# Biased multi-head attention, then gated three-expert causal attention, with layer norms

A Trainium2 kernel in raw Bass, and a series of changes to it. Each change is traced through the code, then its result is given.

The kernel handles 128 sequences in 32 groups of four, and every engine walks the same step list `BODY`, with stage "B" one group behind stage "A". Stage "A" normalises `x`, attends with 12 heads under the bias `adj` and adds the projection to the residual; stage "B" normalises again, convolves one query, attends with three gated experts under a causal mask and adds its own projection. TensorE writes into a ring of five PSUM banks for "A" and three for "B"; ScalarE and VectorE empty them into SBUF, GpSimd scales and normalises, and the sync queue moves data in and out. The operands of "qk", "v" and "proj" are split into a high and a low part in float32r, and several buffers, such as `S` and `yT_hi`, alternate by `b % 2`. The order comes from semaphores such as `products`, `evacuated` and `hi_ready`, whose wait values `count` computes from the group number.

## The inputs

The reference program's inputs, by name, type and shape:

~~~text
x: float32 [128, 128, 384]
adj: float32 [128, 128, 128]
L0_gnn_Wq: float32 [384, 384]
L0_gnn_Wk: float32 [384, 384]
L0_gnn_Wv: float32 [384, 384]
L0_gnn_bv: float32 [384]
L0_gnn_Wo: float32 [384, 384]
L0_gnn_bo: float32 [384]
L0_ffn_Wqk: float32 [384, 768]
L0_ffn_bqk: float32 [768]
L0_ffn_Wv: float32 [3, 384, 128]
L0_ffn_bv: float32 [3, 128]
L0_ffn_conv_w: float32 [128, 1, 3]
L0_ffn_conv_b: float32 [128]
L0_ffn_glob: float32 [4, 128]
L0_ffn_pos_bias: float32 [64, 64]
L0_ffn_Wg1: float32 [384, 32]
L0_ffn_bg1: float32 [32]
L0_ffn_Wg2: float32 [32, 3]
L0_ffn_bg2: float32 [3]
L0_ffn_Wp: float32 [384, 384]
L0_ffn_bp: float32 [384]
~~~

## The kernel

This version passes the check below.

~~~python
from contextlib import ExitStack
import concourse.bass as bass
from concourse import mybir
P = 128
ALU = mybir.AluOpType
ACT = mybir.ActivationFunctionType
AXX = mybir.AxisListType.X
F32 = mybir.dt.float32
F32R = mybir.dt.float32r
NB, T, C = 128, 128, 384
GB = 4
NG = NB // GB
KC = C // P
NH, HD = 12, 32
HPC = P // HD
SLOT = [(h % HPC) * KC + h // HPC for h in range(NH)]
NE = 3
GH = 32
VG = C + GH
EPS = 1e-5
A_SCALE = float(C) ** -0.5
B_SCALE = float(P) ** -0.5
MASKED = 1.0e30
A_RING, B_RING = 5, 3
def heads_scores(b):
    return [("A", "score", b, j) for j in range(HPC)]
def heads_out(b):
    return [("A", "turn", b, c) for c in range(KC)] + [("A", "mix", b, 0)]
BODY = (
    [("A", "hT", c, 0) for c in range(KC)]
    + [("A", "res", 0, 0), ("B", "res", 0, 0)]
    + [("A", "qk", m, 0) for m in range(2 * KC)]
    + [("A", "v", 0, 0)] + heads_scores(0) + [("A", "v", 1, 0)] + heads_scores(1)
    + [("A", "v", 2, 0), ("A", "v", 3, 0), ("A", "norm", 0, 0)]
    + [("B", "hT", c, 0) for c in range(KC)]
    + [("B", "qk", 0, 0), ("B", "qk", 1, 0), ("A", "norm", 1, 0), ("B", "qk", 2, 0)]
    + heads_out(0) + heads_scores(2)
    + [("B", "qk", 3, 0), ("B", "conv", 0, 0), ("B", "qk", 4, 0)]
    + heads_out(1) + heads_scores(3)
    + [("A", "adj", 0, 0), ("B", "qk", 5, 0), ("A", "norm", 2, 0), ("A", "proj", 0, 0)]
    + [("B", "v", 0, 0), ("A", "ln2", 0, 0), ("B", "v", 1, 0), ("A", "norm", 3, 0)]
    + [("A", "proj", 1, 0), ("B", "v", 2, 0), ("B", "v", 3, 0), ("B", "gate", 0, 0), ("A", "ln2", 1, 0)]
    + heads_out(2)
    + [("B", "score", 0, 0), ("B", "score", 1, 0), ("B", "gate", 1, 0), ("A", "proj", 2, 0)]
    + heads_out(3)
    + [("B", "gate", 2, 0), ("A", "ln2", 2, 0)]
    + [("A", "proj", 3, 0), ("B", "norm", 0, 0), ("B", "norm", 1, 0), ("A", "ln1", 0, 0)]
    + [("B", "turn", 0, 0), ("B", "mix", 0, 0), ("B", "score", 2, 0), ("A", "ln2", 3, 0)]
    + [("B", "turn", 1, 0), ("B", "mix", 1, 0), ("B", "score", 3, 0)]
    + [("B", "proj", 0, 0), ("B", "norm", 2, 0), ("B", "proj", 1, 0), ("B", "norm", 3, 0)]
    + [("B", "turn", 2, 0), ("B", "mix", 2, 0), ("B", "turn", 3, 0), ("B", "mix", 3, 0)]
    + [("B", "proj", 2, 0), ("B", "proj", 3, 0)]
)
EVAC = {"hT": "dve", "qk": "act", "v": "dve", "score": "dve", "turn": "act", "mix": "dve", "proj": "dve"}
JOBS = {s: [x for x in BODY if x[0] == s and x[1] in EVAC] for s in "AB"}
RING = {"A": A_RING, "B": B_RING}
EVACS = {(s, e): sum(EVAC[x[1]] == e for x in JOBS[s]) for s in "AB" for e in ("act", "dve")}
GATE_LINKS = 18
def count(group, per_group, k):
    if isinstance(group, int):
        return group * per_group + k
    i, off = group
    v = i if per_group == 1 else i * per_group
    k += off * per_group
    return v + k if k else v
def static_zero(group):
    return isinstance(group, int) and group == 0
def build(nc, x, adj, wq, wk, wv, wo, a_bv, a_bo, wqk, bqk, wv2, wg1, wp, b_bv, bg1, wg2, bg2, b_bp,
          conv_w, conv_b, out):
    with ExitStack() as ctx:
        def sb(name, shape, dt=F32):
            return ctx.enter_context(nc.sbuf_tensor(name, shape, dt))
        def sem(name):
            return ctx.enter_context(nc.semaphore(name))
        bank = {s: [ctx.enter_context(nc.psum_tensor(f"{s}_bank{k}", [P, 512], F32)) for k in range(RING[s])]
                for s in "AB"}
        def parts(name, n):
            return sb(f"{name}_hi", [P, KC, n], F32R), sb(f"{name}_lo", [P, KC, n], F32R)
        WQ, WK, WV, WO = (parts(n, C) for n in ("wq", "wk", "wv", "wo"))
        WQ2, WK2, WP = (parts(n, C) for n in ("wq2", "wk2", "wp"))
        WV2 = parts("wv2g", VG)
        ident = sb("ident", [P, P])
        later = sb("later", [P, P])
        half = sb("half", [P, GB])
        bv_row = sb("bv_row", [P, C])
        bo_row = sb("bo_row", [P, C])
        bvg_row = sb("bvg_row", [P, VG])
        bp_row = sb("bp_row", [P, C])
        bg2_row = sb("bg2_row", [P, NE])
        wg2_row = sb("wg2_row", [P, NE, GH])
        bqk_col = sb("bqk_col", [P, 2 * KC])
        bq_neg = sb("bq_neg", [P, KC])
        conv_in = sb("conv_in", [P, 4])
        conv_neg = sb("conv_neg", [P, 4])
        conv_b0 = sb("conv_b0", [P, 1])
        xin = sb("xin", [P, GB, C])
        xres = sb("xres", [P, GB, C])
        h1 = sb("h1", [P, GB, C])
        hT_hi = sb("hT_hi", [P, KC, GB * T], F32R)
        hT_lo = sb("hT_lo", [P, KC, GB * T], F32R)
        qT = sb("qT", [P, KC, GB * T])
        kT = sb("kT", [P, KC, GB * T])
        V = sb("V", [P, GB, C])
        S = [sb(f"S{k}", [P, NH, T]) for k in range(2)]
        PT = [sb(f"PT{k}", [P, HPC * T]) for k in range(KC)]
        oT_hi = [sb(f"oT_hi{k}", [P, KC, T], F32R) for k in range(2)]
        oT_lo = [sb(f"oT_lo{k}", [P, KC, T], F32R) for k in range(2)]
        adj2 = sb("adj2", [P, GB, T])
        bn1 = sb("bn1", [P, GB, 6])
        mv1 = sb("mv1", [P, GB, 2])
        ve1 = sb("ve1", [P, GB])
        rstd1 = sb("rstd1", [P, GB])
        smin = [sb(f"smin{k}", [P, NH]) for k in range(2)]
        smax = [sb(f"smax{k}", [P, NH]) for k in range(2)]
        ssum = [sb(f"ssum{k}", [P, NH]) for k in range(2)]
        live = [sb(f"live{k}", [P, NH]) for k in range(2)]
        live2 = [sb(f"live2{k}", [P, NH]) for k in range(2)]
        rinv = [sb(f"rinv{k}", [P, NH]) for k in range(2)]
        rowf = [sb(f"rowf{k}", [P, NH]) for k in range(2)]
        x1 = sb("x1", [P, GB, C])
        x1res = sb("x1res", [P, GB, C])
        h2 = sb("h2", [P, GB, C])
        q2 = sb("q2", [P, KC, GB * T])
        k2 = sb("k2", [P, KC, GB * T])
        q2raw = sb("q2raw", [P, GB * T])
        V2 = sb("V2", [P, GB, VG])
        S2 = [sb(f"S2{k}", [P, NE, T]) for k in range(2)]
        PT2 = [sb(f"PT2{k}", [P, NE * T]) for k in range(2)]
        yT_hi = [sb(f"yT_hi{k}", [P, KC, T], F32R) for k in range(2)]
        yT_lo = [sb(f"yT_lo{k}", [P, KC, T], F32R) for k in range(2)]
        bn2 = sb("bn2", [P, GB, 6])
        mv2 = sb("mv2", [P, GB, 2])
        ve2 = sb("ve2", [P, GB])
        rstd2 = sb("rstd2", [P, GB])
        s2min = [sb(f"s2min{k}", [P, NE]) for k in range(2)]
        s2sum = [sb(f"s2sum{k}", [P, NE]) for k in range(2)]
        r2inv = [sb(f"r2inv{k}", [P, NE]) for k in range(2)]
        row2f = [sb(f"row2f{k}", [P, NE]) for k in range(2)]
        g_hid = sb("g_hid", [P, GB, GH])
        g_prod = q2raw[:, 0:NE * GB * GH].rearrange("p (e b n) -> p e b n", e=NE, b=GB)
        g_tmp = [sb(f"g_tmp{k}", [P, NE, GB]) for k in range(9)]
        g_col = [sb(f"g_col{k}", [P, GB]) for k in range(7)]
        g_w = sb("g_w", [P, NE, GB])
        products = {"A": sem("a_products"), "B": sem("b_products")}
        evacuated = {(s, e): sem(f"{s.lower()}_{e}_evacuated") for s in "AB" for e in ("act", "dve")}
        hi_ready = {"A": sem("a_hi_ready"), "B": sem("b_hi_ready")}
        consts_loaded, raw_loaded = sem("consts_loaded"), sem("raw_loaded")
        consts_built, consts_zeroed = sem("consts_built"), sem("consts_zeroed")
        w_hi, w_lo, bias_scaled = sem("w_hi"), sem("w_lo"), sem("bias_scaled")
        x_loaded, adj_loaded, adj_scaled, stored = sem("x_loaded"), sem("adj_loaded"), sem("adj_scaled"), sem("stored")
        stats1, moments1, vareps1, rstd1_done, h1_ready = (sem(n) for n in (
            "stats1", "moments1", "vareps1", "rstd1_done", "h1_ready"))
        stats2, moments2, vareps2, rstd2_done, h2_ready = (sem(n) for n in (
            "stats2", "moments2", "vareps2", "rstd2_done", "h2_ready"))
        xres_ready, x1res_ready = sem("xres_ready"), sem("x1res_ready")
        biased, exped, guard, row_factor, normed = (sem(n) for n in (
            "biased", "exped", "guard", "row_factor", "normed"))
        raw_query, conv_step, exped2, sums_inverted2, row_factor2, normed2 = (sem(n) for n in (
            "raw_query", "conv_step", "exped2", "sums_inverted2", "row_factor2", "normed2"))
        gate_step, gate_exp = sem("gate_step"), sem("gate_exp")
        def index(step):
            return JOBS[step[0]].index(step)
        def bank_of(step):
            return bank[step[0]][index(step) % RING[step[0]]]
        def wait_products(eng, step, g):
            eng.wait_ge(products[step[0]], count(g, len(JOBS[step[0]]), index(step) + 1))
        def wait_evacuated(eng, step, g):
            s, e = step[0], EVAC[step[1]]
            n = sum(EVAC[x[1]] == e for x in JOBS[s][:index(step) + 1])
            eng.wait_ge(evacuated[s, e], count(g, EVACS[s, e], n))
        def wait_bank(eng, step, g):
            s, j = step[0], index(step) - RING[step[0]]
            if j < 0:
                if static_zero(g):
                    return
                g = g - 1 if isinstance(g, int) else (g[0], g[1] - 1)
                j += -(-len(JOBS[s]) // RING[s]) * RING[s]
                if j >= len(JOBS[s]):
                    j -= RING[s]
            wait_evacuated(eng, JOBS[s][j], g)
        def apart(eng):
            eng.wait_ge(consts_built, 1)
        def following(g):
            return g + 1 if isinstance(g, int) else (g[0], g[1] + 1)
        def groups(eng, do):
            for step in BODY:
                if step[0] == "A":
                    do(step, 0, False)
            for step in BODY:
                do(step, 1 if step[0] == "A" else 0, False)
            with eng.Fori(0, NG - 3) as i:
                for step in BODY:
                    do(step, (i, 2) if step[0] == "A" else (i, 1), False)
            for step in BODY:
                do(step, NG - 1 if step[0] == "A" else NG - 2, True)
            for step in BODY:
                if step[0] == "B":
                    do(step, NG - 1, True)
        def dram_group(t, g):
            if isinstance(g, int):
                return t[g * GB:(g + 1) * GB].rearrange("b t c -> t b c")
            i, off = g
            return t[bass.ds((i + off) * GB if off else i * GB, GB)].rearrange("b t c -> t b c")
        raw = [(wq, WQ, S[0], C), (wk, WK, S[1], C), (wv, WV, q2, C), (wo, WO, k2, C),
               (wqk[:, :, 0:C], WQ2, x1, C), (wqk[:, :, C:2 * C], WK2, x1res, C), (wp, WP, h2, C)]
        def staged(t, n):
            flat = t[:].rearrange("p a b -> p (a b)")
            return flat[:, 0:KC * n].rearrange("p (c n) -> p c n", c=KC)
        rows = [(a_bv, bv_row[:]), (a_bo, bo_row[:]), (b_bv, bvg_row[:, 0:C]), (bg1, bvg_row[:, C:VG]),
                (b_bp, bp_row[:]), (bg2, bg2_row[:])]
        block = ctx.enter_context(nc.Block())
        @block.sync
        def _(sp):
            sp.dma_start(xin[:], dram_group(x, 0)).then_inc(x_loaded, 16)
            sp.dma_start(adj2[:], dram_group(adj, 0)).then_inc(adj_loaded, 16)
            for src, _, stage, n in raw:
                sp.dma_start(staged(stage, n), src).then_inc(raw_loaded, 16)
            v2_raw = staged(V2, VG)
            sp.dma_start(v2_raw[:, :, 0:C], wv2).then_inc(raw_loaded, 16)
            sp.dma_start(v2_raw[:, :, C:VG], wg1).then_inc(raw_loaded, 16)
            for src, dst in rows:
                sp.dma_start(dst, src.unsqueeze(0).broadcast_to([P, dst.shape[1]])).then_inc(consts_loaded, 16)
            sp.dma_start(wg2_row[:], wg2.unsqueeze(0).broadcast_to([P, NE, GH])).then_inc(consts_loaded, 16)
            sp.dma_start(bqk_col[:], bqk).then_inc(consts_loaded, 16)
            sp.dma_start(conv_in[:, 0:3], conv_w).then_inc(consts_loaded, 16)
            sp.dma_start(conv_in[:, 3:4], conv_b).then_inc(consts_loaded, 16)
            def do(step, g, last):
                stage, kind, b, _ = step
                if (stage, kind) == ("A", "res") and not last:
                    sp.wait_ge(xres_ready, count(g, 1, 1))
                    sp.dma_start(xin[:], dram_group(x, following(g))).then_inc(x_loaded, 16)
                if (stage, kind) == ("A", "adj") and not last:
                    wait_evacuated(sp, ("A", "score", GB - 1, HPC - 1), g)
                    sp.dma_start(adj2[:], dram_group(adj, following(g))).then_inc(adj_loaded, 16)
                if (stage, kind) == ("B", "proj"):
                    wait_evacuated(sp, step, g)
                    if isinstance(g, int):
                        dst = out[g * GB + b]
                    else:
                        dst = out[bass.ds(g[0] * GB + (g[1] * GB + b), 1)].rearrange("b t c -> (b t) c")
                    sp.dma_start(dst, x1res[:, b, :]).then_inc(stored, 16)
            groups(sp, do)
            sp.wait_ge(stored, 16 * NB)
        @block.tensor
        def _(pe):
            pe.wait_ge(w_lo, 8)
            pe.wait_ge(consts_built, 1)
            def three_pass(dst, left, right):
                pairs = [(0, 0), (0, 1), (1, 0)]
                for c in range(KC):
                    for n, (a, b) in enumerate(pairs):
                        mm = nc.tensor.matmul(dst, left(c)[a], right(c)[b], start=(c == 0 and n == 0),
                                              stop=(c == KC - 1 and n == 2))
                return mm
            def tok(b):
                return slice(b * T, (b + 1) * T)
            def do(step, g, last):
                stage, kind, b, c = step
                if kind not in EVAC:
                    return
                A = stage == "A"
                wait_bank(pe, step, g)
                dst = bank_of(step)
                if kind == "hT":
                    if b == 0:
                        if A:
                            pe.wait_ge(h1_ready, count(g, 1, 1))
                        else:
                            pe.wait_ge(h2_ready, count(g, GB, GB))
                    h = h1 if A else h2
                    for n in range(GB):
                        mm = nc.tensor.transpose(dst[:, tok(n)], h[:, n, b * P:(b + 1) * P], ident[:])
                elif kind == "qk":
                    if b == 0:
                        wait_evacuated(pe, (stage, "hT", KC - 1, 0), g)
                    W = ((WQ, WK) if A else (WQ2, WK2))[b // KC]
                    m = b % KC
                    mm = three_pass(dst[:, :], lambda c: [w[:, c, m * P:(m + 1) * P] for w in W],
                                    lambda c: [h[:, c, :] for h in (hT_hi, hT_lo)])
                elif kind == "v":
                    W, n = (WV, C) if A else (WV2, VG)
                    mm = three_pass(dst[:, 0:n], lambda c: [h[:, c, tok(b)] for h in (hT_hi, hT_lo)],
                                    lambda c: [w[:, c, :] for w in W])
                elif kind == "score" and A:
                    if b == 0:
                        wait_evacuated(pe, ("A", "qk", 2 * KC - 1, 0), g)
                    r = slice(c * HD, (c + 1) * HD)
                    for k in range(KC):
                        mm = nc.tensor.matmul(dst[:, tok(k)], qT[r, k, tok(b)], kT[r, k, tok(b)],
                                              start=True, stop=True)
                elif kind == "score":
                    if b == 0:
                        wait_evacuated(pe, ("B", "qk", 2 * KC - 1, 0), g)
                        pe.wait_ge(conv_step, count(g, 2, 2))
                    for e in range(NE):
                        mm = nc.tensor.matmul(dst[:, tok(e)], q2[:, e, tok(b)], k2[:, e, tok(b)],
                                              start=True, stop=True)
                elif kind == "turn" and A:
                    pe.wait_ge(normed, count(g, GB * KC, b * KC + c + 1))
                    for j in range(HPC):
                        mm = nc.tensor.transpose(dst[:, tok(j)], S[b % 2][:, c * HPC + j, :], ident[:])
                elif kind == "turn":
                    pe.wait_ge(normed2, count(g, GB, b + 1))
                    for e in range(NE):
                        mm = nc.tensor.transpose(dst[:, tok(e)], S2[b % 2][:, e, :], ident[:])
                elif kind == "mix" and A:
                    wait_evacuated(pe, ("A", "v", b, 0), g)
                    wait_evacuated(pe, ("A", "turn", b, KC - 1), g)
                    for k in range(KC):
                        for j in range(HPC):
                            h = k * HPC + j
                            mm = nc.tensor.matmul(dst[j * HD:(j + 1) * HD, tok(k)], V[:, b, h * HD:(h + 1) * HD],
                                                  PT[SLOT[h] // HPC][:, tok(SLOT[h] % HPC)],
                                                  start=True, stop=True)
                elif kind == "mix":
                    wait_evacuated(pe, ("B", "v", b, 0), g)
                    wait_evacuated(pe, ("B", "turn", b, 0), g)
                    for e in range(NE):
                        mm = nc.tensor.matmul(dst[:, tok(e)], V2[:, b, e * P:(e + 1) * P], PT2[b % 2][:, tok(e)],
                                              start=True, stop=True)
                elif kind == "proj":
                    wait_evacuated(pe, (stage, "mix", b, 0), g)
                    L = (oT_hi[b % 2], oT_lo[b % 2]) if A else (yT_hi[b % 2], yT_lo[b % 2])
                    W = WO if A else WP
                    mm = three_pass(dst[:, 0:C], lambda c: [t[:, c, :] for t in L], lambda c: [w[:, c, :] for w in W])
                mm.then_inc(products[stage], 1)
            groups(pe, do)
        @block.scalar
        def _(act):
            act.wait_ge(raw_loaded, 16 * 9)
            for _, (hi, _), stage, n in raw:
                nc.scalar.activation(hi[:], staged(stage, n), ACT.Copy).then_inc(w_hi, 1)
            nc.scalar.activation(WV2[0][:], staged(V2, VG), ACT.Copy).then_inc(w_hi, 1)
            act.wait_ge(bias_scaled, 3)
            act.wait_ge(w_lo, 8)
            def do(step, g, last):
                stage, kind, b, c = step
                A = stage == "A"
                src = bank_of(step) if kind in EVAC else None
                if kind == "hT":
                    wait_products(act, step, g)
                    nc.scalar.activation(hT_hi[:, b, :], src[:, :], ACT.Copy).then_inc(hi_ready[stage], 1)
                elif kind == "qk" and A:
                    wait_products(act, step, g)
                    if b < KC:
                        ins = nc.scalar.activation(qT[:, b, :], src[:, :], ACT.Copy, scale=-A_SCALE)
                    else:
                        ins = nc.scalar.activation(kT[:, b - KC, :], src[:, :], ACT.Copy)
                    ins.then_inc(evacuated["A", "act"], 1)
                elif kind == "qk":
                    wait_products(act, step, g)
                    if b == 0:
                        nc.scalar.activation(q2raw[:], src[:, :], ACT.Identity, bias=bqk_col[:, 0:1])
                        ins = nc.scalar.activation(q2[:, 0, :], src[:, :], ACT.Identity, bias=conv_b0[:, 0:1],
                                                   scale=conv_neg[:, 1:2])
                    elif b < KC:
                        ins = nc.scalar.activation(q2[:, b, :], src[:, :], ACT.Identity, bias=bq_neg[:, b:b + 1],
                                                   scale=-B_SCALE)
                    else:
                        ins = nc.scalar.activation(k2[:, b - KC, :], src[:, :], ACT.Identity, bias=bqk_col[:, b:b + 1])
                    ins.then_inc(evacuated["B", "act"], 1)
                elif kind == "score" and A:
                    wait_evacuated(act, step, g)
                    for h in range(c * KC, (c + 1) * KC):
                        ins = nc.scalar.activation(S[b % 2][:, h, :], S[b % 2][:, h, :], ACT.Exp,
                                                   bias=smin[b % 2][:, h:h + 1], scale=-1.0,
                                                   accum_out=ssum[b % 2][:, h:h + 1])
                    if c == HPC - 1:
                        ins.then_inc(exped, 1)
                elif kind == "score":
                    wait_evacuated(act, step, g)
                    for e in range(NE):
                        ins = nc.scalar.activation(S2[b % 2][:, e, :], S2[b % 2][:, e, :], ACT.Exp,
                                                   bias=s2min[b % 2][:, e:e + 1], scale=-1.0,
                                                   accum_out=s2sum[b % 2][:, e:e + 1])
                    ins.then_inc(exped2, 1)
                elif kind == "turn":
                    wait_products(act, step, g)
                    dst = PT[c][:, :] if A else PT2[b % 2][:, :]
                    nc.scalar.activation(dst, src[:, 0:dst.shape[1]], ACT.Copy).then_inc(evacuated[stage, "act"], 1)
                elif kind == "mix":
                    wait_products(act, step, g)
                    hi = oT_hi[b % 2] if A else yT_hi[b % 2]
                    nc.scalar.activation(hi[:].rearrange("p c t -> p (c t)"), src[:, 0:C],
                                         ACT.Copy).then_inc(hi_ready[stage], 1)
                elif kind == "gate" and b < 2:
                    act.wait_ge(gate_step, count(g, GATE_LINKS, (6, 11)[b]))
                    nc.scalar.activation(g_tmp[(2, 5)[b]][:], g_tmp[(1, 4)[b]][:], ACT.Exp).then_inc(gate_exp, 1)
            groups(act, do)
        @block.vector
        def _(dve):
            for n_done, (_, (hi, lo), stage, n) in enumerate(raw):
                dve.wait_ge(w_hi, n_done + 1)
                nc.vector.tensor_tensor(lo[:], staged(stage, n), hi[:].bitcast(F32), ALU.subtract).then_inc(w_lo, 1)
            dve.wait_ge(w_hi, 8)
            nc.vector.tensor_tensor(WV2[1][:], staged(V2, VG), WV2[0][:].bitcast(F32), ALU.subtract).then_inc(w_lo, 1)
            dve.wait_ge(consts_loaded, 16 * (len(rows) + 4))
            nc.vector.tensor_scalar(bq_neg[:], bqk_col[:, 0:KC], -B_SCALE, None, ALU.mult).then_inc(bias_scaled, 1)
            nc.vector.tensor_scalar(conv_neg[:], conv_in[:], -B_SCALE, None, ALU.mult).then_inc(bias_scaled, 1)
            dve.wait_ge(bias_scaled, 2)
            nc.vector.scalar_tensor_tensor(out=conv_b0[:], in0=bqk_col[:, 0:1], scalar=conv_neg[:, 1:2],
                                           in1=conv_neg[:, 3:4], op0=ALU.mult, op1=ALU.add).then_inc(bias_scaled, 1)
            dve.wait_ge(w_lo, 8)
            dve.wait_ge(consts_built, 1)
            def layernorm1(g):
                dve.wait_ge(x_loaded, count(g, 16, 16))
                for b in range(GB):
                    ins = nc.vector.bn_stats(bn1[:, b, :], xin[:, b, :])
                ins.then_inc(stats1, 1)
                apart(dve)
                dve.wait_ge(stats1, count(g, 1, 1))
                for b in range(GB):
                    ins = nc.vector.bn_aggr(mv1[:, b, :], bn1[:, b, :])
                ins.then_inc(moments1, 1)
            layernorm1(0)
            def gate(part, g):
                k = [(0, 6, 12)[part]]
                def link(ins):
                    ins.then_inc(gate_step, 1)
                    k[0] += 1
                    dve.wait_ge(gate_step, count(g, GATE_LINKS, k[0]))
                def over_e(t):
                    return t[:].rearrange("p e b -> p b e")
                def each_e(col):
                    return col[:].unsqueeze(1).broadcast_to([P, NE, GB])
                logit, shifted, e1, gates, d2, e2, above, lowest, sel = g_tmp
                lmax, esum, einv, gmax, gmin, wsum, winv = g_col
                v = nc.vector
                if part == 0:
                    wait_evacuated(dve, ("B", "v", GB - 1, 0), g)
                    link(v.tensor_scalar(g_hid[:], V2[:, :, C:VG], 0.0, None, ALU.max))
                    for e in range(NE):
                        ins = v.tensor_tensor(g_prod[:, e], g_hid[:],
                                              wg2_row[:, e, :].unsqueeze(1).broadcast_to([P, GB, GH]), ALU.mult)
                    link(ins)
                    link(v.tensor_reduce(sel[:], g_prod, AXX, ALU.add))
                    link(v.tensor_tensor(logit[:], sel[:], bg2_row[:].unsqueeze(2).broadcast_to([P, NE, GB]), ALU.add))
                    ins = v.tensor_reduce(lmax[:], over_e(logit), AXX, ALU.max)
                    link(ins)
                    v.tensor_tensor(shifted[:], logit[:], each_e(lmax), ALU.subtract).then_inc(gate_step, 1)
                elif part == 1:
                    dve.wait_ge(gate_exp, count(g, 2, 1))
                    link(v.tensor_reduce(esum[:], over_e(e1), AXX, ALU.add))
                    link(v.reciprocal(einv[:], esum[:]))
                    link(v.tensor_tensor(gates[:], e1[:], each_e(einv), ALU.mult))
                    v.tensor_reduce(gmin[:], over_e(gates), AXX, ALU.min)
                    link(v.tensor_reduce(gmax[:], over_e(gates), AXX, ALU.max))
                    v.tensor_tensor(d2[:], gates[:], each_e(gmax), ALU.subtract).then_inc(gate_step, 1)
                    v.tensor_tensor(above[:], gates[:], each_e(gmin), ALU.not_equal)
                    v.tensor_tensor(lowest[:], gates[:], each_e(gmin), ALU.is_equal).then_inc(gate_step, 1)
                else:
                    dve.wait_ge(gate_step, count(g, GATE_LINKS, 12))
                    v.tensor_copy(sel[:, 2, :], above[:, 2, :])
                    link(v.tensor_tensor(sel[:, 0:2, :], above[:, 0:2, :], lowest[:, 1:3, :], ALU.max))
                    link(v.tensor_tensor(sel[:, 0, :], sel[:, 0, :], lowest[:, 2, :], ALU.max))
                    dve.wait_ge(gate_exp, count(g, 2, 2))
                    link(v.tensor_tensor(gates[:], e2[:], sel[:], ALU.mult))
                    link(v.tensor_reduce(wsum[:], over_e(gates), AXX, ALU.add))
                    link(v.reciprocal(winv[:], wsum[:]))
                    link(v.tensor_tensor(g_w[:], gates[:], each_e(winv), ALU.mult))
            def do(step, g, last):
                stage, kind, b, c = step
                A = stage == "A"
                src = bank_of(step) if kind in EVAC else None
                freed = evacuated[stage, "dve"]
                if kind == "hT":
                    hi_n = KC + GB
                    dve.wait_ge(hi_ready[stage], count(g, hi_n, b + 1))
                    nc.vector.tensor_tensor(hT_lo[:, b, :], src[:, :], hT_hi[:, b, :].bitcast(F32),
                                            ALU.subtract).then_inc(freed, 1)
                elif kind == "mix":
                    dve.wait_ge(hi_ready[stage], count(g, KC + GB, KC + b + 1))
                    hi, lo = (oT_hi[b % 2], oT_lo[b % 2]) if A else (yT_hi[b % 2], yT_lo[b % 2])
                    nc.vector.tensor_tensor(lo[:].rearrange("p c t -> p (c t)"), src[:, 0:C],
                                            hi[:].rearrange("p c t -> p (c t)").bitcast(F32),
                                            ALU.subtract).then_inc(freed, 1)
                elif kind == "v":
                    wait_products(dve, step, g)
                    V_b, row = (V[:, b, :], bv_row) if A else (V2[:, b, :], bvg_row)
                    nc.vector.tensor_tensor(V_b, src[:, 0:row.shape[1]], row[:], ALU.add).then_inc(freed, 1)
                elif kind == "score" and A:
                    if b == 0 and c == 0:
                        dve.wait_ge(adj_scaled, count(g, 1, 1))
                    apart(dve)
                    wait_products(dve, step, g)
                    for j in range(KC):
                        h = c * KC + j
                        ins = nc.vector.tensor_tensor_reduce(
                            S[b % 2][:, h, :], src[:, j * T:(j + 1) * T], adj2[:, b, :], 1.0, 3.0e38,
                            ALU.add, ALU.min, smin[b % 2][:, h:h + 1])
                    ins.then_inc(biased, 1)
                    dve.wait_ge(biased, count(g, GB * HPC, b * HPC + c + 1))
                    hs = slice(c * KC, (c + 1) * KC)
                    nc.vector.tensor_reduce(smax[b % 2][:, hs], S[b % 2][:, hs, :], AXX, ALU.max).then_inc(freed, 1)
                elif kind == "score":
                    apart(dve)
                    wait_products(dve, step, g)
                    for e in range(NE):
                        ins = nc.vector.tensor_tensor_reduce(
                            S2[b % 2][:, e, :], src[:, e * T:(e + 1) * T], later[:], 1.0, 3.0e38,
                            ALU.add, ALU.min, s2min[b % 2][:, e:e + 1])
                    ins.then_inc(freed, 1)
                elif kind == "norm" and A:
                    k = b % 2
                    nc.vector.tensor_scalar(live[k][:], smin[k][:], 0.0, None, ALU.not_equal).then_inc(guard, 1)
                    dve.wait_ge(guard, count(g, 2 * GB, 2 * b + 1))
                    dve.wait_ge(exped, count(g, GB, b + 1))
                    nc.vector.reciprocal(rinv[k][:], ssum[k][:])
                    nc.vector.scalar_tensor_tensor(out=live2[k][:], in0=smax[k][:], scalar=0.0, in1=live[k][:],
                                                   op0=ALU.not_equal, op1=ALU.max).then_inc(guard, 1)
                    dve.wait_ge(guard, count(g, 2 * GB, 2 * b + 2))
                    nc.vector.tensor_tensor(rowf[k][:], rinv[k][:], live2[k][:], ALU.mult).then_inc(row_factor, 1)
                elif kind == "norm":
                    k = b % 2
                    dve.wait_ge(exped2, count(g, GB, b + 1))
                    nc.vector.reciprocal(r2inv[k][:], s2sum[k][:]).then_inc(sums_inverted2, 1)
                    dve.wait_ge(sums_inverted2, count(g, GB, b + 1))
                    dve.wait_ge(gate_step, count(g, GATE_LINKS, GATE_LINKS))
                    nc.vector.tensor_tensor(row2f[k][:], r2inv[k][:], g_w[:, :, b], ALU.mult).then_inc(row_factor2, 1)
                elif kind == "proj" and A:
                    wait_products(dve, step, g)
                    dve.wait_ge(xres_ready, count(g, 1, 1))
                    if not static_zero(g):
                        dve.wait_ge(x1res_ready, count(g, 1, 0))
                    nc.vector.tensor_tensor(x1[:, b, :], src[:, 0:C], xres[:, b, :], ALU.add).then_inc(freed, 1)
                elif kind == "proj":
                    wait_products(dve, step, g)
                    dve.wait_ge(x1res_ready, count(g, 1, 1))
                    nc.vector.tensor_tensor(x1res[:, b, :], src[:, 0:C], x1res[:, b, :], ALU.add).then_inc(freed, 1)
                elif kind == "ln2":
                    wait_evacuated(dve, ("A", "proj", b, 0), g)
                    nc.vector.bn_stats(bn2[:, b, :], x1[:, b, :]).then_inc(stats2, 1)
                    apart(dve)
                    dve.wait_ge(stats2, count(g, GB, b + 1))
                    nc.vector.bn_aggr(mv2[:, b, :], bn2[:, b, :]).then_inc(moments2, 1)
                elif kind == "ln1" and not last:
                    layernorm1(following(g))
                elif kind == "conv":
                    wait_evacuated(dve, ("B", "qk", 0, 0), g)
                    q = q2[:, 0, :].rearrange("p (b t) -> p b t", b=GB)
                    r = q2raw[:].rearrange("p (b t) -> p b t", b=GB)
                    nc.vector.scalar_tensor_tensor(out=q[:, :, 1:T], in0=r[:, :, 0:T - 1], scalar=conv_neg[:, 0:1],
                                                   in1=q[:, :, 1:T], op0=ALU.mult, op1=ALU.add).then_inc(conv_step, 1)
                    dve.wait_ge(conv_step, count(g, 2, 1))
                    nc.vector.scalar_tensor_tensor(out=q[:, :, 0:T - 1], in0=r[:, :, 1:T], scalar=conv_neg[:, 2:3],
                                                   in1=q[:, :, 0:T - 1], op0=ALU.mult, op1=ALU.add).then_inc(conv_step, 1)
                elif kind == "gate":
                    gate(b, g)
            groups(dve, do)
        @block.gpsimd
        def _(pool):
            nc.gpsimd.memset(ident[:], 0.0)
            nc.gpsimd.memset(half[:], -0.5)
            nc.gpsimd.memset(later[:], 0.0).then_inc(consts_zeroed, 1)
            pool.wait_ge(consts_zeroed, 1)
            nc.gpsimd.affine_select(out=later[:], in_=later[:], compare_op=ALU.is_ge, fill=MASKED, base=0,
                                    pattern=[[-1, P]], channel_multiplier=1)
            nc.gpsimd.affine_select(out=ident[:], in_=ident[:], compare_op=ALU.not_equal, fill=1.0, base=0,
                                    pattern=[[-1, P]], channel_multiplier=1).then_inc(consts_built, 1)
            pool.wait_ge(consts_built, 1)
            pool.wait_ge(consts_loaded, 16 * (len(rows) + 4))
            pool.wait_ge(w_lo, 8)
            def scale_adj(g):
                apart(pool)
                pool.wait_ge(adj_loaded, count(g, 16, 16))
                nc.gpsimd.tensor_scalar(adj2[:], adj2[:], -2.0, None, ALU.mult).then_inc(adj_scaled, 1)
            def layernorm1(g):
                apart(pool)
                pool.wait_ge(moments1, count(g, 1, 1))
                nc.gpsimd.tensor_scalar(ve1[:], mv1[:, :, 1], EPS, None, ALU.add).then_inc(vareps1, 1)
                pool.wait_ge(vareps1, count(g, 1, 1))
                nc.gpsimd.tensor_tensor(rstd1[:], ve1[:], half[:], ALU.pow).then_inc(rstd1_done, 1)
                apart(pool)
                pool.wait_ge(rstd1_done, count(g, 1, 1))
                for b in range(GB):
                    ins = nc.gpsimd.tensor_scalar(h1[:, b, :], xin[:, b, :], mv1[:, b, 0:1], rstd1[:, b:b + 1],
                                                  ALU.subtract, ALU.mult)
                ins.then_inc(h1_ready, 1)
            scale_adj(0)
            layernorm1(0)
            def do(step, g, last):
                stage, kind, b, c = step
                A = stage == "A"
                if kind == "res" and A:
                    if not static_zero(g):
                        before = g - 1 if isinstance(g, int) else (g[0], g[1] - 1)
                        wait_evacuated(pool, ("A", "proj", GB - 1, 0), before)
                    nc.gpsimd.tensor_tensor(xres[:], xin[:], bo_row[:].unsqueeze(1).broadcast_to([P, GB, C]),
                                            ALU.add).then_inc(xres_ready, 1)
                elif kind == "res":
                    wait_evacuated(pool, ("A", "proj", GB - 1, 0), g)
                    pool.wait_ge(moments2, count(g, GB, GB))
                    if not static_zero(g):
                        pool.wait_ge(stored, count(g, 16 * GB, 0))
                    nc.gpsimd.tensor_tensor(x1res[:], x1[:], bp_row[:].unsqueeze(1).broadcast_to([P, GB, C]),
                                            ALU.add).then_inc(x1res_ready, 1)
                elif kind == "norm" and A:
                    pool.wait_ge(row_factor, count(g, GB, b + 1))
                    for n in range(KC):
                        hs = slice(n * HPC, (n + 1) * HPC)
                        nc.gpsimd.tensor_tensor(S[b % 2][:, hs, :], S[b % 2][:, hs, :],
                                                rowf[b % 2][:, hs].unsqueeze(2).broadcast_to([P, HPC, T]),
                                                ALU.mult).then_inc(normed, 1)
                elif kind == "norm":
                    pool.wait_ge(row_factor2, count(g, GB, b + 1))
                    nc.gpsimd.tensor_tensor(S2[b % 2][:], S2[b % 2][:],
                                            row2f[b % 2][:].unsqueeze(2).broadcast_to([P, NE, T]),
                                            ALU.mult).then_inc(normed2, 1)
                elif kind == "ln2":
                    apart(pool)
                    pool.wait_ge(moments2, count(g, GB, b + 1))
                    nc.gpsimd.tensor_scalar(ve2[:, b:b + 1], mv2[:, b, 1:2], EPS, None, ALU.add).then_inc(vareps2, 1)
                    pool.wait_ge(vareps2, count(g, GB, b + 1))
                    nc.gpsimd.tensor_tensor(rstd2[:, b:b + 1], ve2[:, b:b + 1], half[:, 0:1],
                                            ALU.pow).then_inc(rstd2_done, 1)
                    apart(pool)
                    pool.wait_ge(rstd2_done, count(g, GB, b + 1))
                    nc.gpsimd.tensor_scalar(h2[:, b, :], x1[:, b, :], mv2[:, b, 0:1], rstd2[:, b:b + 1],
                                            ALU.subtract, ALU.mult).then_inc(h2_ready, 1)
                elif kind == "ln1" and not last:
                    wait_products(pool, ("A", "hT", KC - 1, 0), g)
                    layernorm1(following(g))
                elif kind == "adj" and not last:
                    scale_adj(following(g))
            groups(pool, do)
def kernel(**inputs):
    import numpy as np
    import concourse.bacc as bacc
    from concourse.bass_utils import run_bass_kernel_spmd
    def rows(w):
        w = np.asarray(w)
        return np.ascontiguousarray(w.reshape(w.shape[0] // P, P, w.shape[1]).transpose(1, 0, 2))
    def flat(name):
        return np.ascontiguousarray(np.asarray(inputs[name]).reshape(-1))
    a, f = "L0_gnn_", "L0_ffn_"
    wv2 = np.asarray(inputs[f + "Wv"]).transpose(1, 0, 2).reshape(C, C)
    arrays = {
        "x": np.ascontiguousarray(inputs["x"]),
        "adj": np.ascontiguousarray(inputs["adj"]),
        "wq": rows(np.asarray(inputs[a + "Wq"]).T),
        "wk": rows(np.asarray(inputs[a + "Wk"]).T),
        "wv": rows(np.asarray(inputs[a + "Wv"]).T),
        "wo": rows(np.asarray(inputs[a + "Wo"]).T),
        "a_bv": flat(a + "bv"),
        "a_bo": flat(a + "bo"),
        "wqk": rows(inputs[f + "Wqk"]),
        "bqk": np.ascontiguousarray(np.asarray(inputs[f + "bqk"]).reshape(2 * KC, P).T),
        "wv2": rows(wv2),
        "wg1": rows(inputs[f + "Wg1"]),
        "wp": rows(inputs[f + "Wp"]),
        "b_bv": flat(f + "bv"),
        "bg1": flat(f + "bg1"),
        "wg2": np.ascontiguousarray(np.asarray(inputs[f + "Wg2"]).T),
        "bg2": flat(f + "bg2"),
        "b_bp": flat(f + "bp"),
        "conv_w": np.ascontiguousarray(np.asarray(inputs[f + "conv_w"]).reshape(P, 3)),
        "conv_b": np.ascontiguousarray(np.asarray(inputs[f + "conv_b"]).reshape(P, 1)),
    }
    nc = bacc.Bacc("TRN2", target_bir_lowering=False, num_devices=1)
    aps = {n: nc.dram_tensor(f"in_{n}", v.shape, F32, kind="ExternalInput").ap() for n, v in arrays.items()}
    out = nc.dram_tensor("out", (NB, T, C), F32, kind="ExternalOutput").ap()
    build(nc, out=out, **aps)
    r = run_bass_kernel_spmd(nc, [{f"in_{n}": v for n, v in arrays.items()}], core_ids=[0])
    return r.results[0]["out"]
~~~

## The check

Each version is built for the chip and then run in the instruction-level simulator with its race detector on. The run must end, and the outputs must be finite and agree with the reference within bounds. A version can fail by a data race (a PSUM bank conflict among them), a semaphore race, a deadlock, NaN or inf, wrong values, a read of memory that it has not written, or a refusal by the build. The simulator fills memory that was never written with NaN and refuses most reads of bytes that still belong to an earlier tile.

## Change 1, to the kernel above

~~~diff
--- before.py
+++ after.py
@@ -433,7 +433,7 @@
                         ins = v.tensor_tensor(g_prod[:, e], g_hid[:],
                                               wg2_row[:, e, :].unsqueeze(1).broadcast_to([P, GB, GH]), ALU.mult)
                     link(ins)
-                    link(v.tensor_reduce(sel[:], g_prod, AXX, ALU.add))
+                    link(v.tensor_reduce(sel[:], g_prod[:], AXX, ALU.add))
                     link(v.tensor_tensor(logit[:], sel[:], bg2_row[:].unsqueeze(2).broadcast_to([P, NE, GB]), ALU.add))
                     ins = v.tensor_reduce(lmax[:], over_e(logit), AXX, ALU.max)
                     link(ins)
@@ -470,7 +470,7 @@
                                             ALU.subtract).then_inc(freed, 1)
                 elif kind == "mix":
                     dve.wait_ge(hi_ready[stage], count(g, KC + GB, KC + b + 1))
-                    hi, lo = (oT_hi[b % 2], oT_lo[b % 2]) if A else (yT_hi[b % 2], yT_lo[b % 2])
+                    hi, lo = (oT_hi[b % 2], oT_lo[b % 2]) if A else (yT_hi[0], yT_lo[0])
                     nc.vector.tensor_tensor(lo[:].rearrange("p c t -> p (c t)"), src[:, 0:C],
                                             hi[:].rearrange("p c t -> p (c t)").bitcast(F32),
                                             ALU.subtract).then_inc(freed, 1)
~~~

The change passes `g_prod[:]` instead of `g_prod` to the gate's `tensor_reduce`, and makes VectorE's stage "B" "mix" step use `yT_hi[0]` and `yT_lo[0]` for every `b`. Two things are to be checked: whether `g_prod[:]` names the same elements of `q2raw` as `g_prod`, and whether each `yT_lo` buffer that "proj" reads holds the remainder of that `b`'s "mix".

`g_prod` is an access pattern: columns 0 to 383 of `q2raw`, viewed as 3 × 4 × 32. The line above already indexes it as `g_prod[:, e]`, and `[:]` takes the whole view. The reduce sums the same 32 values into each of the 12 entries of `sel`, so this place holds.

In stage "B" of group 0 TensorE's order is "mix" 1, "score" 3, "proj" 0. "proj" 0 reads `yT_lo[0]` after `evacuated["B", "dve"]` reaches 10, which "mix" 0 posts, and its bank wait is on "turn" 1. VectorE's "mix" 1, the 12th increment, is not among its waits. That step now also writes `yT_lo[0]`, and waits only for `hi_ready["B"]` at 5, which follows TensorE's "mix" 1 and says nothing of "proj" 0. The write and the reads of `yT_lo[0]` have no order.

A second fault is that `yT_lo[1]` has lost its writer, yet "proj" 1 reads it. "proj" 1 waits for the 12th increment, posted by the unordered write itself, so the race is met first.

Verdict: it fails with a data race.

Result: the version failed with a data race.

~~~text
RaceCondition: Single-core race (core 0)
WRITE(yT_lo0) without proper synchronization with prior op READ(yT_lo0) which is PE instruction #693, but this WRITE is only synchronized with PE instructions through #687.
Prior Instruction I-1056 :  PE Matmult out=[dt.float32@B_bank0_set:[[512, 128], [1, 384]]] in=[dt.float32r@wp_hi_set:[[1152, 128], [1, 384]], dt.float32r@yT_lo0_set:[[384, 128], [1, 128]]] start_tensor_calc=False stop_tensor_calc=False tile_size=(128, 128) tile_position=(0, 0) 
Current Instruction I-4102 : DVE TensorTensor wait:S[b_hi_ready]>=5 out=[dt.float32r@yT_lo0_set:[[384, 128], [1, 384]]] in=[dt.float32@B_bank1_set:[[512, 128], [1, 384]], dt.float32@yT_hi0_set:[[384, 128], [1, 384]]] op=AluOpType.subtract  update:S[b_dve_evacuated]++1
~~~

## Change 2, to the kernel above

~~~diff
--- before.py
+++ after.py
@@ -188,9 +188,9 @@
                     do(step, 0, False)
             for step in BODY:
                 do(step, 1 if step[0] == "A" else 0, False)
-            with eng.Fori(0, NG - 3) as i:
+            with eng.Fori(2, NG - 1) as i:
                 for step in BODY:
-                    do(step, (i, 2) if step[0] == "A" else (i, 1), False)
+                    do(step, (i, 0) if step[0] == "A" else (i, -1), False)
             for step in BODY:
                 do(step, NG - 1 if step[0] == "A" else NG - 2, True)
             for step in BODY:
@@ -565,12 +565,10 @@
                 pool.wait_ge(adj_loaded, count(g, 16, 16))
                 nc.gpsimd.tensor_scalar(adj2[:], adj2[:], -2.0, None, ALU.mult).then_inc(adj_scaled, 1)
             def layernorm1(g):
-                apart(pool)
                 pool.wait_ge(moments1, count(g, 1, 1))
                 nc.gpsimd.tensor_scalar(ve1[:], mv1[:, :, 1], EPS, None, ALU.add).then_inc(vareps1, 1)
                 pool.wait_ge(vareps1, count(g, 1, 1))
                 nc.gpsimd.tensor_tensor(rstd1[:], ve1[:], half[:], ALU.pow).then_inc(rstd1_done, 1)
-                apart(pool)
                 pool.wait_ge(rstd1_done, count(g, 1, 1))
                 for b in range(GB):
                     ins = nc.gpsimd.tensor_scalar(h1[:, b, :], xin[:, b, :], mv1[:, b, 0:1], rstd1[:, b:b + 1],
@@ -607,13 +605,11 @@
                                             row2f[b % 2][:].unsqueeze(2).broadcast_to([P, NE, T]),
                                             ALU.mult).then_inc(normed2, 1)
                 elif kind == "ln2":
-                    apart(pool)
                     pool.wait_ge(moments2, count(g, GB, b + 1))
                     nc.gpsimd.tensor_scalar(ve2[:, b:b + 1], mv2[:, b, 1:2], EPS, None, ALU.add).then_inc(vareps2, 1)
                     pool.wait_ge(vareps2, count(g, GB, b + 1))
                     nc.gpsimd.tensor_tensor(rstd2[:, b:b + 1], ve2[:, b:b + 1], half[:, 0:1],
                                             ALU.pow).then_inc(rstd2_done, 1)
-                    apart(pool)
                     pool.wait_ge(rstd2_done, count(g, GB, b + 1))
                     nc.gpsimd.tensor_scalar(h2[:, b, :], x1[:, b, :], mv2[:, b, 0:1], rstd2[:, b:b + 1],
                                             ALU.subtract, ALU.mult).then_inc(h2_ready, 1)
~~~

The change runs the `Fori` from 2 to `NG - 1` with offsets 0 and -1, and removes the `apart(pool)` calls from GpSimd's `layernorm1` and "ln2". Two things are to be checked: whether `count`, `wait_bank` and the DRAM slices name the same groups with the new offsets, and whether the waits on `vareps1`, `rstd1_done`, `vareps2` and `rstd2_done` order every dependent GpSimd read.

`Fori(2, NG - 1)` makes 29 trips with `i` from 2 to 30. `(i, 0)` names "A" groups 2 to 30 and `(i, -1)` names "B" groups 1 to 29, the groups that `i + 2` and `i + 1` named from 0. `count` adds `off * per_group` to `k`, so a "B" wait for 18 `gate_step` links becomes `18 * i`, which is 18(i − 1) + 18. `wait_bank` steps back to offsets -1 and -2, groups 1 and 0 at `i` = 2. `following` gives `(i, 1)`, whose last slice is batches 124 to 127; the `out` index runs from 4 to 119.

`apart(pool)` waits for `consts_built` at 1, a level GpSimd itself waits for before `scale_adj(0)`. The GPSIMD Engine Reference page of the Trainium skill asks for a semaphore wait where cores share data. Here `vareps1` and `rstd1_done` rise once per group and are awaited at g + 1 before `ve1` and `rstd1` are read. `vareps2` and `rstd2_done` rise four times and are awaited at 4g + b + 1. Every dependent read keeps its wait.

Verdict: it passes the check.

Result: the version passed the check.

## Change 3, on top of change 2

~~~diff
--- before.py
+++ after.py
@@ -380,7 +380,7 @@
                     nc.scalar.activation(dst, src[:, 0:dst.shape[1]], ACT.Copy).then_inc(evacuated[stage, "act"], 1)
                 elif kind == "mix":
                     wait_products(act, step, g)
-                    hi = oT_hi[b % 2] if A else yT_hi[b % 2]
+                    hi = oT_hi[b % 2] if A else yT_hi[0]
                     nc.scalar.activation(hi[:].rearrange("p c t -> p (c t)"), src[:, 0:C],
                                          ACT.Copy).then_inc(hi_ready[stage], 1)
                 elif kind == "gate" and b < 2:
@@ -565,10 +565,12 @@
                 pool.wait_ge(adj_loaded, count(g, 16, 16))
                 nc.gpsimd.tensor_scalar(adj2[:], adj2[:], -2.0, None, ALU.mult).then_inc(adj_scaled, 1)
             def layernorm1(g):
+                apart(pool)
                 pool.wait_ge(moments1, count(g, 1, 1))
                 nc.gpsimd.tensor_scalar(ve1[:], mv1[:, :, 1], EPS, None, ALU.add).then_inc(vareps1, 1)
                 pool.wait_ge(vareps1, count(g, 1, 1))
                 nc.gpsimd.tensor_tensor(rstd1[:], ve1[:], half[:], ALU.pow).then_inc(rstd1_done, 1)
+                apart(pool)
                 pool.wait_ge(rstd1_done, count(g, 1, 1))
                 for b in range(GB):
                     ins = nc.gpsimd.tensor_scalar(h1[:, b, :], xin[:, b, :], mv1[:, b, 0:1], rstd1[:, b:b + 1],
@@ -605,11 +607,13 @@
                                             row2f[b % 2][:].unsqueeze(2).broadcast_to([P, NE, T]),
                                             ALU.mult).then_inc(normed2, 1)
                 elif kind == "ln2":
+                    apart(pool)
                     pool.wait_ge(moments2, count(g, GB, b + 1))
                     nc.gpsimd.tensor_scalar(ve2[:, b:b + 1], mv2[:, b, 1:2], EPS, None, ALU.add).then_inc(vareps2, 1)
                     pool.wait_ge(vareps2, count(g, GB, b + 1))
                     nc.gpsimd.tensor_tensor(rstd2[:, b:b + 1], ve2[:, b:b + 1], half[:, 0:1],
                                             ALU.pow).then_inc(rstd2_done, 1)
+                    apart(pool)
                     pool.wait_ge(rstd2_done, count(g, GB, b + 1))
                     nc.gpsimd.tensor_scalar(h2[:, b, :], x1[:, b, :], mv2[:, b, 0:1], rstd2[:, b:b + 1],
                                             ALU.subtract, ALU.mult).then_inc(h2_ready, 1)
~~~

The change makes ScalarE write the high part of every stage "B" "mix" to `yT_hi[0]`, and adds `apart(pool)` calls to GpSimd's `layernorm1` and "ln2". Two things are to be checked: whether the `yT_hi[b % 2]` that VectorE and "proj" read holds that `b`'s "mix", and whether each added wait on `consts_built` can be met where it stands.

ScalarE's "mix" step writes `yT_hi`, and for stage "B" it now stores every `b` in `yT_hi[0]`. VectorE's "mix" step still takes `(yT_hi[b % 2], yT_lo[b % 2])`. For `b` = 0 both name buffer 0. For `b` = 1 of group 0 VectorE passes `hi_ready["B"]` at 5, three "hT" and two "mix", and its subtract reads `yT_hi[1]`. ScalarE's assignment no longer reaches that buffer, so the subtract reads bytes that were never written.

The diff holds a second fault: "mix" 1 overwrites `yT_hi[0]` with no order against the reads of "proj" 0. In TensorE's queue the three matmuls of "score" 3 stand between "mix" 1 and "proj" 0, while VectorE's read is released directly by the increment on ScalarE's write. The unwritten buffer is met first.

Each added `apart(pool)` waits for `consts_built` at 1. GpSimd's second `affine_select` posts that 1, and GpSimd waits for it before its first `layernorm1(0)`, so these waits are met where they stand.

Verdict: it reads memory that it has not written, or goes out of bounds.

Result: the version read memory that it had not written, or went out of bounds.

~~~text
RuntimeError: Attempt to read data for sbuf tensor yT_hi1 (id: 84) accessed memory that's uninitialized
~~~

## Change 4, to the kernel above

~~~diff
--- before.py
+++ after.py
@@ -530,7 +530,6 @@
                 elif kind == "ln2":
                     wait_evacuated(dve, ("A", "proj", b, 0), g)
                     nc.vector.bn_stats(bn2[:, b, :], x1[:, b, :]).then_inc(stats2, 1)
-                    apart(dve)
                     dve.wait_ge(stats2, count(g, GB, b + 1))
                     nc.vector.bn_aggr(mv2[:, b, :], bn2[:, b, :]).then_inc(moments2, 1)
                 elif kind == "ln1" and not last:
@@ -561,11 +560,9 @@
             pool.wait_ge(consts_loaded, 16 * (len(rows) + 4))
             pool.wait_ge(w_lo, 8)
             def scale_adj(g):
-                apart(pool)
                 pool.wait_ge(adj_loaded, count(g, 16, 16))
                 nc.gpsimd.tensor_scalar(adj2[:], adj2[:], -2.0, None, ALU.mult).then_inc(adj_scaled, 1)
             def layernorm1(g):
-                apart(pool)
                 pool.wait_ge(moments1, count(g, 1, 1))
                 nc.gpsimd.tensor_scalar(ve1[:], mv1[:, :, 1], EPS, None, ALU.add).then_inc(vareps1, 1)
                 pool.wait_ge(vareps1, count(g, 1, 1))
~~~

The change removes the `apart` calls from VectorE's "ln2" and GpSimd's `scale_adj`, and the first one from GpSimd's `layernorm1`. Two things are to be checked: whether the wait on `stats2` orders `bn_aggr` after the write of `bn2`, and whether the waits on `adj_loaded` and `moments1` order GpSimd's reads of `adj2` and `mv1` after their writers.

`nc.vector.bn_stats(bn2[:, b, :], x1[:, b, :]).then_inc(stats2, 1)` posts one increment per "ln2", four per group. `dve.wait_ge(stats2, count(g, GB, b + 1))` asks for 4g + b + 1, a value that only this `b`'s increment reaches, so `bn_aggr` reads a finished `bn2[:, b, :]`. The removed `apart(dve)` asked for `consts_built` at 1, which VectorE already waits for before `layernorm1(0)`; it ordered nothing about `bn2`.

Each `adj2` DMA adds 16 to `adj_loaded`, and `scale_adj` waits for 16(g + 1), the full increment of group g's load. The next load waits until VectorE has evacuated "score" (3, 3), which lies behind its wait on `adj_scaled`, so two loads never fill one count together. In `layernorm1` VectorE puts the `moments1` increment on the last of four `bn_aggr`. VectorE runs in order, so the level g + 1 that GpSimd awaits covers all of `mv1`. GpSimd also waits for `consts_built` before both functions, so the removed waits were already met.

Verdict: it passes the check.

Result: the version passed the check.

## Change 5, to the kernel above

~~~diff
--- before.py
+++ after.py
@@ -52,9 +52,21 @@
     + [("B", "proj", 2, 0), ("B", "proj", 3, 0)]
 )
 EVAC = {"hT": "dve", "qk": "act", "v": "dve", "score": "dve", "turn": "act", "mix": "dve", "proj": "dve"}
-JOBS = {s: [x for x in BODY if x[0] == s and x[1] in EVAC] for s in "AB"}
 RING = {"A": A_RING, "B": B_RING}
-EVACS = {(s, e): sum(EVAC[x[1]] == e for x in JOBS[s]) for s in "AB" for e in ("act", "dve")}
+EXTRA = {
+    "pe": [], "act": [("A", "score"), ("B", "score"), ("A", "hT"), ("B", "hT"), ("A", "mix"), ("B", "mix"), ("B", "gate")],
+    "dve": [("A", "norm"), ("B", "norm"), ("A", "ln1"), ("A", "ln2"), ("B", "conv"), ("B", "gate")],
+    "pool": [("A", "res"), ("B", "res"), ("A", "norm"), ("B", "norm"), ("A", "ln1"), ("A", "ln2"), ("A", "adj")],
+    "sp": [("A", "res"), ("A", "adj"), ("B", "proj")],
+}
+def works(engine, step):
+    kind = step[1]
+    if engine == "pe":
+        return kind in EVAC
+    if engine == "act" and step == ("B", "gate", 2, 0):
+        return False
+    return EVAC.get(kind) == engine or step[:2] in EXTRA[engine]
+ORDER = {e: [x for x in BODY if works(e, x)] for e in EXTRA}
 GATE_LINKS = 18
 def count(group, per_group, k):
     if isinstance(group, int):
@@ -158,42 +170,46 @@
         raw_query, conv_step, exped2, sums_inverted2, row_factor2, normed2 = (sem(n) for n in (
             "raw_query", "conv_step", "exped2", "sums_inverted2", "row_factor2", "normed2"))
         gate_step, gate_exp = sem("gate_step"), sem("gate_exp")
+        jobs = {s: [x for x in ORDER["pe"] if x[0] == s] for s in "AB"}
+        evacs = {(s, e): [x for x in ORDER[e] if x[0] == s and EVAC.get(x[1]) == e]
+                 for s in "AB" for e in ("act", "dve")}
         def index(step):
-            return JOBS[step[0]].index(step)
+            return jobs[step[0]].index(step)
         def bank_of(step):
             return bank[step[0]][index(step) % RING[step[0]]]
         def wait_products(eng, step, g):
-            eng.wait_ge(products[step[0]], count(g, len(JOBS[step[0]]), index(step) + 1))
+            eng.wait_ge(products[step[0]], count(g, len(jobs[step[0]]), index(step) + 1))
         def wait_evacuated(eng, step, g):
             s, e = step[0], EVAC[step[1]]
-            n = sum(EVAC[x[1]] == e for x in JOBS[s][:index(step) + 1])
-            eng.wait_ge(evacuated[s, e], count(g, EVACS[s, e], n))
+            done = evacs[s, e]
+            eng.wait_ge(evacuated[s, e], count(g, len(done), done.index(step) + 1))
         def wait_bank(eng, step, g):
             s, j = step[0], index(step) - RING[step[0]]
             if j < 0:
                 if static_zero(g):
                     return
                 g = g - 1 if isinstance(g, int) else (g[0], g[1] - 1)
-                j += -(-len(JOBS[s]) // RING[s]) * RING[s]
-                if j >= len(JOBS[s]):
+                j += -(-len(jobs[s]) // RING[s]) * RING[s]
+                if j >= len(jobs[s]):
                     j -= RING[s]
-            wait_evacuated(eng, JOBS[s][j], g)
+            wait_evacuated(eng, jobs[s][j], g)
         def apart(eng):
             eng.wait_ge(consts_built, 1)
         def following(g):
             return g + 1 if isinstance(g, int) else (g[0], g[1] + 1)
-        def groups(eng, do):
-            for step in BODY:
+        def groups(eng, name, do):
+            order = ORDER[name]
+            for step in order:
                 if step[0] == "A":
                     do(step, 0, False)
-            for step in BODY:
+            for step in order:
                 do(step, 1 if step[0] == "A" else 0, False)
             with eng.Fori(0, NG - 3) as i:
-                for step in BODY:
+                for step in order:
                     do(step, (i, 2) if step[0] == "A" else (i, 1), False)
-            for step in BODY:
+            for step in order:
                 do(step, NG - 1 if step[0] == "A" else NG - 2, True)
-            for step in BODY:
+            for step in order:
                 if step[0] == "B":
                     do(step, NG - 1, True)
         def dram_group(t, g):
@@ -239,7 +255,7 @@
                     else:
                         dst = out[bass.ds(g[0] * GB + (g[1] * GB + b), 1)].rearrange("b t c -> (b t) c")
                     sp.dma_start(dst, x1res[:, b, :]).then_inc(stored, 16)
-            groups(sp, do)
+            groups(sp, "sp", do)
             sp.wait_ge(stored, 16 * NB)
         @block.tensor
         def _(pe):
@@ -278,6 +294,8 @@
                     mm = three_pass(dst[:, :], lambda c: [w[:, c, m * P:(m + 1) * P] for w in W],
                                     lambda c: [h[:, c, :] for h in (hT_hi, hT_lo)])
                 elif kind == "v":
+                    if b == 0:
+                        wait_evacuated(pe, (stage, "hT", KC - 1, 0), g)
                     W, n = (WV, C) if A else (WV2, VG)
                     mm = three_pass(dst[:, 0:n], lambda c: [h[:, c, tok(b)] for h in (hT_hi, hT_lo)],
                                     lambda c: [w[:, c, :] for w in W])
@@ -324,7 +342,7 @@
                     W = WO if A else WP
                     mm = three_pass(dst[:, 0:C], lambda c: [t[:, c, :] for t in L], lambda c: [w[:, c, :] for w in W])
                 mm.then_inc(products[stage], 1)
-            groups(pe, do)
+            groups(pe, "pe", do)
         @block.scalar
         def _(act):
             act.wait_ge(raw_loaded, 16 * 9)
@@ -386,7 +404,7 @@
                 elif kind == "gate" and b < 2:
                     act.wait_ge(gate_step, count(g, GATE_LINKS, (6, 11)[b]))
                     nc.scalar.activation(g_tmp[(2, 5)[b]][:], g_tmp[(1, 4)[b]][:], ACT.Exp).then_inc(gate_exp, 1)
-            groups(act, do)
+            groups(act, "act", do)
         @block.vector
         def _(dve):
             for n_done, (_, (hi, lo), stage, n) in enumerate(raw):
@@ -546,7 +564,7 @@
                                                    in1=q[:, :, 0:T - 1], op0=ALU.mult, op1=ALU.add).then_inc(conv_step, 1)
                 elif kind == "gate":
                     gate(b, g)
-            groups(dve, do)
+            groups(dve, "dve", do)
         @block.gpsimd
         def _(pool):
             nc.gpsimd.memset(ident[:], 0.0)
@@ -622,7 +640,7 @@
                     layernorm1(following(g))
                 elif kind == "adj" and not last:
                     scale_adj(following(g))
-            groups(pool, do)
+            groups(pool, "pool", do)
 def kernel(**inputs):
     import numpy as np
     import concourse.bacc as bacc
~~~

The change gives each engine its own step list in `ORDER`, derives `jobs` and `evacs` from those lists, and adds a wait on the last "hT" before the first "v". Two things are to be checked: whether `works` keeps every step on which an engine's `do` acts, and whether the counts from `jobs` and `evacs` match the increments of `products` and `evacuated`.

`works` keeps a step when `EVAC` names the engine or `EXTRA` lists its first two fields. VectorE gets "hT", "v", "score", "mix" and "proj" from `EVAC`, and "norm", "ln1", "ln2", "conv" and "gate" from `EXTRA`. ScalarE gets "qk" and "turn", plus "score", "hT", "mix" and "gate"; the dropped gate 2 fails its own test `b < 2`. GpSimd's list covers "res", "norm", "ln1", "ln2" and "adj", the sync queue's covers "res", "adj" and "B" "proj", and TensorE keeps every kind in `EVAC`. Each branch of each `do` is still reached.

All lists filter `BODY`, so the relative order stays. `jobs` holds 49 steps for "A" and 29 for "B", one `products` increment each. `evacs` holds 18 and 31 steps for "A", 10 and 19 for "B", on ScalarE and VectorE, one `evacuated` increment each, so `done.index(step) + 1` is the old sum.

The added wait before "v" 0 asks for the third VectorE evacuation of the group. "qk" 0, earlier on TensorE, waits for the same value, so it is already met.

Verdict: it passes the check.

Result: the version passed the check.

## Change 6, to the kernel above

~~~diff
--- before.py
+++ after.py
@@ -188,9 +188,9 @@
                     do(step, 0, False)
             for step in BODY:
                 do(step, 1 if step[0] == "A" else 0, False)
-            with eng.Fori(0, NG - 3) as i:
+            with eng.Fori(2, NG - 1) as i:
                 for step in BODY:
-                    do(step, (i, 2) if step[0] == "A" else (i, 1), False)
+                    do(step, (i, 0) if step[0] == "A" else (i, -1), False)
             for step in BODY:
                 do(step, NG - 1 if step[0] == "A" else NG - 2, True)
             for step in BODY:
~~~

The change runs the `Fori` from 2 to `NG - 1` instead of from 0 to `NG - 3`, and passes offsets 0 and -1 instead of 2 and 1. Two things are to be checked: whether `count` and `wait_bank` give the same semaphore values with offsets of zero and below, and whether `dram_group` and the `out` slice address the same groups.

`count((i, off), per_group, k)` returns `i * per_group + off * per_group + k`, leaving out the constant when it is zero. With `i` from 2 to 30 and offset 0, an "A" wait on `products` is 49i + k, equal to 49(i − 2) + 98 + k. For "B" the constant can be zero or negative: 18 gate links give `18 * i`, and the `stored` wait gives 64i − 64, both the values for group i − 1. `count(g, 1, 0)` for `x1res_ready` in "A" gives `i`. `wait_bank` moves to offsets -1 and -2, groups 1 and 0 on the first trip, so no wait goes below a real group.

`following(g)` is `(i, 1)`, so `dram_group` starts at `(i + 1) * 4`, from 12 to 124, and the last slice ends at batch 127. The `out` index is `4 * i + (b - 4)`, from 4 to 119, which is groups 1 to 29. The integer passes before and after the loop cover "A" groups 0, 1 and 31 and "B" groups 0, 30 and 31, so each group appears once per stage.

Verdict: it passes the check.

Result: the version passed the check.

## Change 7, on top of change 6

~~~diff
--- before.py
+++ after.py
@@ -137,7 +137,7 @@
         r2inv = [sb(f"r2inv{k}", [P, NE]) for k in range(2)]
         row2f = [sb(f"row2f{k}", [P, NE]) for k in range(2)]
         g_hid = sb("g_hid", [P, GB, GH])
-        g_prod = q2raw[:, 0:NE * GB * GH].rearrange("p (e b n) -> p e b n", e=NE, b=GB)
+        g_prod = sb("g_prod", [P, NE, GB, GH])
         g_tmp = [sb(f"g_tmp{k}", [P, NE, GB]) for k in range(9)]
         g_col = [sb(f"g_col{k}", [P, GB]) for k in range(7)]
         g_w = sb("g_w", [P, NE, GB])
~~~

The change makes `g_prod` an SBUF tensor of its own instead of a rearranged view of `q2raw`. Two things are to be checked: whether all the tensors, with the `[P, NE, GB, GH]` floats of `g_prod` added, fit in the SBUF available per partition, and whether `tensor_reduce` accepts `g_prod` as written, now that it is a tensor handle.

Before this line `build` has allocated, per partition, 74,496 bytes of weight parts, from seven pairs of 9,216 and `WV2` with 9,984. The group-sized tensors, rows and tables up to `g_hid` bring this to 210,176. The small ones, each padded to a multiple of 32 bytes, add 608 for the constants and statistics, 896 for the 14 of `smin` to `rowf`, and 256 for the eight of `s2min` to `row2f`. That makes 211,936.

The SBUF page of the Trainium skill gives 224 KiB per partition, of which about 208 KiB, 212,992 bytes, remain beside the DMA descriptor scratch. At most 1,056 bytes are left. As a view of `q2raw`, `g_prod` took none; as a tensor of 3 × 4 × 32 floats it asks for 1,536.

`tensor_reduce(sel[:], g_prod, ...)` stands in the function under `@block.vector`, which comes later in `build` than the `sb("g_prod", ...)` call. The allocation therefore fails before that operand is looked at.

Verdict: the build refuses it.

Result: the version was refused by the build.

~~~text
AssertionError: ran out of SBUF while allocating tensor g_prod (dt.float32[128, 3, 4, 32]); need 1536B, have 896B (base=228448, top=229344)
  line 662, in kernel: build(nc, out=out, **aps)
  line 140, in build: g_prod = sb("g_prod", [P, NE, GB, GH])
  line 72, in sb: return ctx.enter_context(nc.sbuf_tensor(name, shape, dt))
~~~

## Change 8, on top of change 6

~~~diff
--- before.py
+++ after.py
@@ -320,7 +320,7 @@
                                               start=True, stop=True)
                 elif kind == "proj":
                     wait_evacuated(pe, (stage, "mix", b, 0), g)
-                    L = (oT_hi[b % 2], oT_lo[b % 2]) if A else (yT_hi[b % 2], yT_lo[b % 2])
+                    L = (oT_hi[b % 2], oT_lo[b % 2]) if A else (yT_hi[0], yT_lo[0])
                     W = WO if A else WP
                     mm = three_pass(dst[:, 0:C], lambda c: [t[:, c, :] for t in L], lambda c: [w[:, c, :] for w in W])
                 mm.then_inc(products[stage], 1)
~~~

The change makes TensorE's stage "B" "proj" read `yT_hi[0]` and `yT_lo[0]` for every `b`, in place of the buffers chosen by `b % 2`. Two things are to be checked: whether `yT_hi[0]` and `yT_lo[0]` hold the "mix" of the same `b` at each "proj", and whether a later "mix" overwrites them after every "proj" that reads them.

In stage "B" ScalarE and VectorE store "mix" `b` in `yT_hi[b % 2]` and `yT_lo[b % 2]`, so "mix" 1 goes to buffer 1. `BODY` runs "mix" 0, "mix" 1, "proj" 0, "proj" 1. "proj" 1 waits for the evacuation of "mix" 1, the 12th VectorE increment of the group, and then reads buffer 0, which holds "mix" 0. "proj" 3 likewise reads "mix" 2. `x1res[:, 1, :]` and `x1res[:, 3, :]` receive the projected attention of the sequence before them, and no "proj" reads buffer 1.

ScalarE's "mix" 2 overwrites `yT_hi[0]` after `products["B"]` reaches 25 in the group. "proj" 0 and "proj" 1 are the 22nd and 23rd, and the TensorE page of the Trainium skill says matmuls complete in program order. Both have read the buffer by then, and the next group's "mix" 0 follows "proj" 3 the same way. Every read is ordered and of written bytes. What remains is the wrong operand: sequences 4g + 1 and 4g + 3, 64 of the 128, are stored with another sequence's term.

Verdict: it gives wrong values.

Result: the version gave wrong values.

~~~text
output 0 (128, 128, 384): relative error 5.525e-01 (under 2e-2 is asked for); farthest at (61, 117, 263): 1.0972522497177124 for -4.174247741699219
~~~
